# A change to a kernel

A Trainium2 kernel in raw Bass. Each change is traced through the code before it is run; then its result is given, and at the end why.

## The inputs

From the reference program:

~~~python
kernel_name = 'mk_gnn_resnorm_d1_gnn_r8_d344b7'
_drawn_inputs = setup_inputs
def setup_inputs(seed: int=0):
    np.random.seed(seed)
    _w = jnp.asarray
    def _rec_inputs():
        import jax
        import jax.numpy as jnp
        _gk = jax.random.key(seed)
        x = -0.000202 + 1 * jax.random.normal(jax.random.fold_in(_gk, 1), (6250, 128), jnp.float32)
        _s = jax.random.randint(jax.random.fold_in(_gk, 2), (50000,), 0, 6250, jnp.int32)
        _d = jax.random.randint(jax.random.fold_in(_gk, 3), (50000,), 0, 6250, jnp.int32)
        _loop = jnp.arange(6250, dtype=jnp.int32)
        src = jnp.concatenate([_s, _d, _loop])
        dst = jnp.concatenate([_d, _s, _loop])
        _o = jnp.argsort(dst, stable=True)
        src = src[_o]
        dst = dst[_o]
        edge_attr_128 = -6.74381e-05 + 0.999835 * jax.random.normal(jax.random.fold_in(_gk, 12), (106250, 128), jnp.float32)
        return (x, src, dst, edge_attr_128)
    x, src, dst, edge_attr_128 = _rec_inputs()
    def _L0_gnn_setup():
        import jax, jax.numpy as jnp
        import numpy as np
        N, E, D, L = (6250, 78125, 128, 2)
        NEG_SLOPE = 0.01
        def _segment_softmax(e, seg, num_segments):
            m = jax.ops.segment_max(e, seg, num_segments=num_segments)
            ex = jnp.exp(e - m[seg])
            s = jax.ops.segment_sum(ex, seg, num_segments=num_segments)
            return ex / s[seg]
        key = jax.random.key(seed)
        ks = jax.random.split(key, 8)
        s = 1.0 / np.sqrt(D)
        return {'x': jax.random.normal(ks[0], (N, D), jnp.float32), 'r_h': jax.random.normal(ks[1], (E, D), jnp.float32), 'src': jax.random.randint(ks[2], (E,), 0, N), 'dst': jax.random.randint(ks[3], (E,), 0, N), 'W': jax.random.normal(ks[4], (L, D, D), jnp.float32) * s, 'Wr': jax.random.normal(ks[5], (L, D, D), jnp.float32) * s, 'Att': jax.random.normal(ks[6], (L, 3 * D), jnp.float32) * s, 'Loop': jax.random.normal(ks[7], (L, D, D), jnp.float32) * s}
    _L0_gnn_all = _L0_gnn_setup()
    _L0_gnn_in = {k: v for k, v in _L0_gnn_all.items() if k in ('W', 'Wr', 'Att', 'Loop')}
    del _L0_gnn_all
    return {'x': x, 'src': src, 'dst': dst, 'edge_attr_128': edge_attr_128, 'L0_gnn_W': _L0_gnn_in['W'], 'L0_gnn_Wr': _L0_gnn_in['Wr'], 'L0_gnn_Att': _L0_gnn_in['Att'], 'L0_gnn_Loop': _L0_gnn_in['Loop']}
def setup_inputs(seed=0):
    import zlib
    import numpy as np
    out = dict(_drawn_inputs(seed))
    spreads = {}
    factors = {}
    for name, (base, spread) in spreads.items():
        noise = np.random.default_rng([zlib.crc32(name.encode()), seed]).standard_normal(out[name].shape)
        drawn = base * np.exp(spread * noise) if base else spread * noise
        out[name] = jnp.asarray(drawn.astype(out[name].dtype))
    for name, factor in factors.items():
        out[name] = (out[name] * factor).astype(out[name].dtype)
    return out
~~~

## The kernel

This version passes the check below. Parts that the changes do not touch are left out, as marked.

~~~python
from contextlib import ExitStack
import concourse.bass as bass
from concourse import mybir
F32 = mybir.dt.float32
I32 = mybir.dt.int32
ALU = mybir.AluOpType
ACT = mybir.ActivationFunctionType
AX = mybir.AxisListType
P = 128
D = 128
K = 13
RING = 4
PARTS = ((0, 7), (7, 11), (11, K))
NEG_SLOPE = 0.01
EPS = 1e-5
BIG = 1e30
TINY = 1e-30
C_ONE = 2 * D
C_HOT = C_ONE + 1
C_ROW = C_HOT + P
C_PITCH = C_ROW + 3
def gnn_program(nc, x, src, dst, dst_flat, edge_attr, weights, rel_weights, att, loop_weights, out, plan):
    N, E, G, L = plan["nodes"], plan["edges"], plan["groups"], plan["layers"]
    GROUP = K * P
    TURNS = G // RING
    FULL_TILES = E // P
    TILES = -(-E // P)
    BLOCKS = N // P + 1
    DUMP = BLOCKS * P
    hidden = nc.dram_tensor("hidden", (N + P, D), F32, kind="Internal").ap()
    row_masks = nc.dram_tensor("row_masks", (G, 4 * P), F32, kind="Internal").ap()
    node_sums = nc.dram_tensor("node_sums", (DUMP + P, C_HOT + 1), F32, kind="Internal").ap()
    with ExitStack() as ctx:
        def sb(name, shape, dt=F32):
            return ctx.enter_context(nc.sbuf_tensor(name, shape, dt))
        def psum(name):
            return ctx.enter_context(nc.psum_tensor(name, [P, 512], F32))
        def sem(name):
            return ctx.enter_context(nc.semaphore(name))
# ... lines 40 to 131 left out
        ps_col = psum("ps_col")
# ... lines 133 to 143 left out
        residual_loaded = [sem(f"residual_loaded{s}") for s in range(RING)]
        gathered = [[sem(f"gathered{s}_{part}") for part in range(len(PARTS))] for s in range(RING)]
        hot_made = sem("hot_made")
        window_turned = sem("window_turned")
# ... lines 148 to 159 left out
        drop_ready = sem("drop_ready")
        drop_made = sem("drop_made")
        alpha_made = sem("alpha_made")
        carry_made = sem("carry_made")
# ... lines 164 to 191 left out
        def node_table(l):
            return x if l == 0 else hidden
        def uses(l, turn):
            return l * TURNS + turn + 1
        def row_uses(l, turn, slot, short):
            extra = 1 if slot == (G - 1) % RING else 0
            return uses(l, turn) + l * extra + (extra if short else 0)
        TILE_STEPS = ("dst_float", "raw", "score", "spread_score", "spread_dst", "lay_out", "other_pen",
                      "same", "masked", "tile_peak", "new_peak", "lowered", "old_lowered", "repeats",
                      "alpha", "old_scale", "weigh", "add_up", "new_sums", "keep_peak", "is_repeat",
                      "dump_gap", "row_float", "row_int")
        BLOCK_STEPS = ("total", "inverse", "mean", "turn", "mean_turned", "window_turned", "product",
                       "relu", "stats", "aggregate", "log", "inv_std", "normalise")
        def tile_before(name, c):
            return len(TILE_STEPS) * (c - 1) + TILE_STEPS.index(name)
        def block_before(name, c):
            return len(BLOCK_STEPS) * (c - 1) + BLOCK_STEPS.index(name)
        def each_tile(eng, l, body):
            with eng.Fori(0, FULL_TILES) as tile:
                body(tile, l * TILES + tile + 1, False)
            if TILES > FULL_TILES:
                body(FULL_TILES, l * TILES + FULL_TILES + 1, True)
        def each_block(eng, l, body):
            with eng.Fori(0, BLOCKS) as blk:
                body(blk, l * BLOCKS + blk + 1)
        def by_path(eng, grouped, anything):
            eng.wait_ge(general_ready, 1)
            chosen = eng.value_load(general[0:1, 0:1], min_val=0, max_val=1)
            with eng.If(chosen > 0):
                anything()
            with eng.Else():
                grouped()
        HALF_A = 8
        EARLY = 3
        WARM = 3
        TURN_AT, FEATURES_AT, ROWS_AT, TURNED_AT = 4, 6, 9, 6
        def step_on(slot, turn, k):
            return (slot + k) % RING, turn + (slot + k) // RING
        def turns(eng, body):
            body(0, True, False)
            with eng.Fori(1, TURNS - 1) as turn:
                body(turn, False, False)
            body(TURNS - 1, False, True)
        DVE_ONES, DVE_DST = 8, 10
        DVE_TURNED = 17
        DVE_MASKS = 27
        DVE_ATT = 45
        DVE_ALL = 53
        SELECTORS = [(identity, 0, -1, 1.0), (shift_down, 1, -1, 1.0), (shift_up, -1, -1, 1.0),
# ... lines 241 to 243 left out
        def _(pool):
# ... lines 245 to 255 left out
            def gather(l, slot):
                for part, (t0, t1) in enumerate(PARTS):
                    for t in range(t0, t1):
                        nc.gpsimd.indirect_dma_start(
                            rows[:, slot, t, 0:D], None, node_table(l)[0:N, :],
                            bass.IndirectOffsetOnAxis(ap=src_idx[:, slot, t:t + 1], axis=0),
                        ).then_inc(gathered[slot][part], 16)
            for slot in range(RING):
                pool.wait_ge(idx_loaded[slot], 16)
# ... lines 265 to 269 left out
                    def body(turn, first, last):
                        for slot in range(RING):
                            if first and l == 0:
                                continue
                            n = l * G + RING * turn + slot + 1
                            pool.wait_ge(summed_up, n - RING)
                            pool.wait_ge(idx_loaded[slot], 16 * uses(l, turn))
                            pool.sem_inc(passed, 1)
                            gather(l, slot)
                    turns(pool, body)
            def anything():
                for slot in range(RING):
                    for part, (t0, t1) in enumerate(PARTS):
                        pool.wait_ge(gathered[slot][part], 16 * (t1 - t0))
                for l in range(L):
                    if l > 0:
                        pool.wait_ge(block_stored, 16 * BLOCKS * l)
                    pool.wait_ge(emptied, 16 * (BLOCKS + 1) * (l + 1))
                    table = node_table(l)[0:DUMP, :]
                    def body(tile, c, short):
                        pool.wait_ge(tile_loaded[l], 48 * (tile + 1))
                        pool.sem_inc(passed, 1)
                        for to, what, index in ((rows[:, 0, 0, 0:D], table, tile_src),
                                                (rows[:, 0, 0, C_HOT:C_ROW], table, tile_dst),
                                                (old_sums[:], node_sums, tile_dst)):
                            nc.gpsimd.indirect_dma_start(
                                to, None, what, bass.IndirectOffsetOnAxis(ap=index[:, 0:1], axis=0),
                            ).then_inc(tile_gathered[l], 16)
                        pool.wait_ge(tile_step, len(TILE_STEPS) * c)
                        pool.sem_inc(passed, 1)
                        nc.gpsimd.indirect_dma_start(
                            node_sums, bass.IndirectOffsetOnAxis(ap=sums_row[:, 0:1], axis=0),
                            new_sums[:], None).then_inc(tile_added, 16)
                    each_tile(pool, l, body)
            by_path(pool, grouped, anything)
        SELECTED = 2 * len(SELECTORS) + 2
        NW = 16 * 4
        @block.sync
        def _(sp):
            def load_edges(l, g, slot, n, short):
                sp.dma_start(src_idx[:, slot, :],
                             src[bass.ds(g, 1)].rearrange("o p t -> (o p) t")).then_inc(idx_loaded[slot], 16)
                if not short:
                    sp.dma_start(rows[:, slot, :, D:2 * D],
                                 edge_attr[bass.ds(g * GROUP, GROUP), :]
# ... lines 315 to 325 left out
            for slot in range(RING):
                load_edges(0, slot, slot, slot + 1, False)
            sp.dma_start(w_sb[:], weights.rearrange("l k n -> k l n")).then_inc(weights_loaded, 16)
            sp.dma_start(wr_sb[:], rel_weights.rearrange("l k n -> k l n")).then_inc(weights_loaded, 16)
# ... lines 330 to 334 left out
            def grouped():
                def store(l, g, slot, n):
                    b = slot % 2
                    at = sp.value_load(base_int[0:1, bass.ds(g, 1)] if not isinstance(g, int)
                                       else base_int[0:1, g:g + 1], min_val=0, max_val=N)
                    sp.wait_ge(result_made, n)
                    sp.sem_inc(passed, 1)
                    if not (isinstance(n, int) and n == 1):
                        sp.wait_ge(stored, 16 * (n - 1))
                    sp.sem_inc(passed, 1)
                    to = out if l == L - 1 else hidden
                    sp.dma_start(to[bass.ds(at, P), :], result[b][:]).then_inc(stored, 16)
                def load_masks(g, slot):
                    sp.dma_start(mask_row[0:1, slot, :],
                                 row_masks[bass.ds(g, 1), :]).then_inc(mask_loaded[slot], 16)
                def load_window(l, g, slot, n):
                    at = sp.value_load(base_int[0:1, bass.ds(g, 1)] if not isinstance(g, int)
                                       else base_int[0:1, g:g + 1], min_val=0, max_val=N)
                    sp.dma_start(window[:, slot, :],
                                 node_table(l)[bass.ds(at, P), :]).then_inc(window_loaded[slot], 16)
                    if not (isinstance(g, int) and g < RING):
                        store(l, g - RING, slot, n - RING)
                    if l == L - 1:
                        sp.dma_start(residual[:, slot, :], x[bass.ds(at, P), :]).then_inc(residual_loaded[slot], 16)
                for l in range(L):
                    def body(turn, first, last):
                        for slot in range(RING):
                            g = RING * turn + slot
                            n = l * G + g + 1
                            if not first:
                                sp.wait_ge(summed_up, n - RING)
                                sp.sem_inc(passed, 1)
                                load_edges(l, g, slot, n, last and slot == RING - 1)
                            elif l > 0:
                                sp.wait_ge(summed_up, n - RING)
                                load_edges(l, g, slot, n, False)
                                load_masks(g, slot)
                                store(l - 1, G - RING + slot, slot, n - RING)
                                continue
                            load_masks(g, slot)
                            load_window(l, g, slot, n)
                        if first and l > 0:
                            sp.wait_ge(stored, 16 * G * l)
                            for slot in range(RING):
                                load_window(l, slot, slot, l * G + slot + 1)
# ... lines 380 to 383 left out
            def anything():
                for slot in range(RING):
                    sp.wait_ge(rows_loaded[slot], 16)
                    for part, (t0, t1) in enumerate(PARTS):
                        sp.wait_ge(gathered[slot][part], 16 * (t1 - t0))
                flat = src.rearrange("g p (t o) -> (g p t) o", o=1)
                for l in range(L):
                    if l > 0:
                        sp.wait_ge(block_stored, 16 * BLOCKS * l)
                    with sp.Fori(0, BLOCKS + 1) as blk:
                        sp.dma_start(node_sums[bass.ds(blk * P, P), :], empty_sums[:]).then_inc(emptied, 16)
                    def load(tile, c, short):
                        wide_rows = E - FULL_TILES * P if short else P
                        sp.dma_start(tile_src[:], flat[bass.ds(tile * P, P), :]).then_inc(tile_loaded[l], 16)
                        sp.dma_start(tile_dst[:], dst_flat[bass.ds(tile * P, P), :]).then_inc(tile_loaded[l], 16)
                        sp.dma_start(rows[0:wide_rows, 0, 0, D:2 * D],
                                     edge_attr[bass.ds(tile * P, wide_rows), :]).then_inc(tile_loaded[l], 16)
                        sp.wait_ge(tile_added, 16 * c)
                        sp.sem_inc(passed, 1)
                    each_tile(sp, l, load)
                    def block_pass(blk, c):
                        at = bass.ds(blk * P, P)
                        sp.dma_start(old_sums[:], node_sums[at, :]).then_inc(block_loaded, 16)
                        sp.dma_start(window[:, 0, :], node_table(l)[at, :]).then_inc(block_loaded, 16)
                        sp.dma_start(residual[:, 0, :], x[at, :]).then_inc(block_loaded, 16)
                        sp.wait_ge(block_step, len(BLOCK_STEPS) * c)
                        sp.sem_inc(passed, 1)
                        to = out if l == L - 1 else hidden
                        sp.dma_start(to[at, :], result[0][:]).then_inc(block_stored, 16)
                        sp.wait_ge(block_stored, 16 * c)
                        sp.sem_inc(passed, 1)
# ... lines 415 to 417 left out
        def _(dve):
            made = [0]
            def step(ins):
                made[0] += 1
                ins.then_inc(dve_made, 1)
                dve.wait_ge(dve_made, made[0])
            V = nc.vector
# ... lines 425 to 479 left out
                for c in range(3):
                    ins = V.tensor_scalar(att_wide[:, l, c, :], ones[:], att_sb[:, 3 * l + c:3 * l + c + 1],
                                          None, ALU.mult)
            step(ins)
            assert made[0] == DVE_ATT
            dve.wait_ge(pe_made, 2)
            step(V.tensor_copy(w_turned[:], ps_turn[:, 0:L * D].rearrange("p (l d) -> p l d", l=L)))
            step(V.tensor_copy(wr_turned[:], ps_turn[:, L * D:2 * L * D].rearrange("p (l d) -> p l d", l=L)))
            dve.wait_ge(pe_made, 3)
            for l in range(L):
                V.tensor_copy(w_loop[:, l, :], ps_sum[l][:, 0:D])
                V.memset(ps_score[l][:, C_ONE:C_ONE + 1], 0.0)
                ins = V.tensor_scalar(dst_wide[:, l, :], ones[:], ps_out[:, l:l + 1], None, ALU.mult)
            step(ins)
            step(V.tensor_reduce(fault_row[:], ps_col[0:1, 0:4], AX.X, ALU.max))
            step(V.tensor_scalar(fault_row[:], fault_row[:], 1.0, None, ALU.min))
            step(V.tensor_scalar(below[:], column[:], partition[:, 0:1], None, ALU.is_lt))
            step(V.memset(empty_sums[:], 0.0))
            step(V.memset(empty_sums[:, C_HOT:C_HOT + 1], -BIG))
            V.tensor_copy(general[:], fault_row[:]).then_inc(general_ready, 1)
            assert made[0] == DVE_ALL, made[0]
            def grouped():
                def hots(slot, turn, tiles):
                    for t in tiles:
                        g = RING * turn + slot
                        at = rel[:, bass.ds(g, 1), t:t + 1].rearrange("p o t -> p (o t)")
                        ins = V.tensor_scalar(rows[:, slot, t, C_HOT:C_ROW], column[:], at, None, ALU.is_equal)
                    ins.then_inc(hot_made, 1)
                def score_group(l, turn, slot, short, before_row):
                    g = RING * turn + slot
                    n = l * G + g + 1
                    b = slot % 2
                    next_slot, next_turn = step_on(slot, turn, 1)
                    dve.wait_ge(hot_made, 2 * n)
                    dve.wait_ge(rows_loaded[slot], 16 * row_uses(l, turn, slot, short))
                    dve.wait_ge(dst_scored, n)
                    for part, (t0, t1) in enumerate(PARTS):
                        dve.wait_ge(gathered[slot][part], 16 * (t1 - t0) * uses(l, turn))
                        for t in range(t0, t1):
                            ins = V.tensor_tensor_reduce(products[:, t, :], rows[:, slot, t, 0:C_ROW],
                                                         ps_score[b][:, 0:C_ROW], 1.0, 0.0, ALU.mult,
                                                         ALU.add, score_raw[:, b, t:t + 1])
                    ins.then_inc(raw_made, 1)
                    dve.wait_ge(raw_made, n)
                    V.scalar_tensor_tensor(score[:, b, :], score_raw[:, b, :], NEG_SLOPE,
                                           score_raw[:, b, :], ALU.mult, ALU.max).then_inc(score_made, 1)
                    dve.wait_ge(score_made, n)
                    fwd_pen = step_pen[:, bass.ds(g, 1), 0:K].rearrange("p o t -> p (o t)")
                    bwd_pen = back_pen[:, bass.ds(g, 1), :].rearrange("p o t -> p (o t)")
                    V.tensor_tensor_scan(run_fwd[:, b, :], fwd_pen, score[:, b, :], -BIG, ALU.add, ALU.max)
                    V.tensor_tensor_scan(run_bwd[:, b, ::-1], bwd_pen, score[:, b, ::-1], -BIG,
                                         ALU.add, ALU.max).then_inc(runs_made, 1)
                    if not short:
                        if not (l == 0 and isinstance(g, int) and g + 1 < RING):
                            dve.wait_ge(summed_up, n + 1 - RING)
                        hots(next_slot, next_turn, range(HALF_A))
                    before_row()
                    dve.wait_ge(row_ready, n)
                    V.tensor_tensor_scan(carried[0:1, b, 0:P], mask_row[0:1, slot, P:2 * P],
                                         ps_row[0:1, 0:P], -BIG, ALU.add, ALU.max)
                    V.tensor_tensor_scan(carried[0:1, b, 2 * P - 1:P - 1:-1],
                                         mask_row[0:1, slot, 4 * P - 1:3 * P - 1:-1],
                                         ps_col[0:1, 2 * P - 1:P - 1:-1], -BIG,
                                         ALU.add, ALU.max).then_inc(carried_made, 1)
                    if not short:
                        hots(next_slot, next_turn, range(HALF_A, K))
                    dve.wait_ge(runs_made, n)
                    V.tensor_tensor(peak_a[:, b, :], run_fwd[:, b, :], run_bwd[:, b, :],
                                    ALU.max).then_inc(peak_a_made, 1)
                    dve.wait_ge(peak_a_made, n)
                    dve.wait_ge(col_ready, n)
                    head = head_pen[:, bass.ds(g, 1), :].rearrange("p o t -> p (o t)")
                    tail = tail_pen[:, bass.ds(g, 1), :].rearrange("p o t -> p (o t)")
                    V.scalar_tensor_tensor(peak_b[:, b, :], head, ps_col[:, 0:1], peak_a[:, b, :],
                                           ALU.add, ALU.max).then_inc(peak_b_made, 1)
                    dve.wait_ge(peak_b_made, n)
                    V.scalar_tensor_tensor(peak[:, b, :], tail, ps_col[:, 1:2], peak_b[:, b, :],
                                           ALU.add, ALU.max).then_inc(peak_made, 1)
                    dve.wait_ge(peak_made, n)
                    V.tensor_tensor(lowered[:, b, :], score[:, b, :], peak[:, b, :],
                                    ALU.subtract).then_inc(lowered_made, 1)
                    dve.wait_ge(drop_ready, n)
                    V.tensor_scalar(drop[:, b:b + 1], ps_col[:, 2:3], 0.0, None,
                                    ALU.min).then_inc(drop_made, 1)
                def inverse_total(n, b):
                    dve.wait_ge(summed_up, n)
                    V.tensor_scalar(total[:, b:b + 1], ps_sum[b][:, C_ONE:C_ONE + 1], TINY, None,
                                    ALU.max).then_inc(total_made, 1)
                    dve.wait_ge(total_made, n)
                    V.reciprocal(inv_total[:, b:b + 1], total[:, b:b + 1]).then_inc(inv_total_made, 1)
                def residual_sum(l, turn, slot):
                    b = slot % 2
                    m = RING * turn + slot + 1
                    dve.wait_ge(out_ready, l * G + m)
                    dve.wait_ge(residual_loaded[slot], 16 * (turn + 1))
                    V.scalar_tensor_tensor(summed[b][:], ps_out[:, 0:D], 0.0, residual[:, slot, :],
                                           ALU.max, ALU.add).then_inc(summed_made, 1)
                    dve.wait_ge(summed_made, m)
                    V.bn_stats(stats[:, b, :], summed[b][:]).then_inc(stats_made, 1)
                    dve.wait_ge(stats_made, m)
                    dve.sem_inc(passed, 1)
                    V.bn_aggr(mean_var[:, b, :], stats[:, b, :]).then_inc(mean_var_made, 1)
                def normalise(l, turn, slot):
                    b = slot % 2
                    m = RING * turn + slot + 1
                    dve.wait_ge(inv_std_made, m)
                    if not (isinstance(m, int) and m <= 2):
                        dve.wait_ge(stored, 16 * (l * G + m - 2))
                    V.tensor_scalar(result[b][:], summed[b][:], mean_var[:, b, 0:1], inv_std[:, b:b + 1],
                                    ALU.subtract, ALU.mult).then_inc(result_made, 1)
                def nothing():
                    pass
                for l in range(L):
                    if l > 0:
                        dve.wait_ge(summed_up, l * G - RING + 1)
                    hots(0, 0, range(HALF_A))
                    hots(0, 0, range(HALF_A, K))
                    score_group(l, 0, 0, False, nothing)
                    def body(turn, first, last):
                        for slot in range(RING):
                            n = l * G + RING * turn + slot + 1
                            has_before = not (first and slot == 0)
                            before = step_on(slot, turn, -1)
                            if has_before:
                                inverse_total(n - 1, 1 - slot % 2)
                            late = has_before and l == L - 1
                            if not (last and slot == RING - 1):
                                after, after_turn = step_on(slot, turn, 1)
                                score_group(l, after_turn, after, last and slot == RING - 2,
                                            (lambda: residual_sum(l, before[1], before[0])) if late else nothing)
                            elif late:
                                residual_sum(l, before[1], before[0])
                            if late:
                                normalise(l, before[1], before[0])
                    turns(dve, body)
                    inverse_total((l + 1) * G, (G - 1) % 2)
                    if l == L - 1:
                        residual_sum(l, TURNS - 1, RING - 1)
                        normalise(l, TURNS - 1, RING - 1)
            def anything():
                col = {n: tile_work[:, i:i + 1] for i, n in enumerate(
                    ("raw", "score", "tile_peak", "new_peak", "lowered", "old_lowered", "repeats",
                     "alpha", "old_scale", "is_repeat", "dump_gap", "row_float"))}
                for l in range(L):
                    dve.wait_ge(score_ready, l + 1)
                    def tile_pass(tile, c, short):
                        dve.wait_ge(tile_loaded[l], 48 * (tile + 1))
                        V.tensor_copy(tile_dst_f[:], tile_dst[:]).then_inc(tile_step, 1)
                        dve.wait_ge(tile_gathered[l], 48 * (tile + 1))
                        dve.wait_ge(tile_step, tile_before("raw", c))
                        V.tensor_tensor_reduce(products[:, 0, :], rows[:, 0, 0, 0:C_ROW], ps_score[0][:, 0:C_ROW],
                                               1.0, 0.0, ALU.mult, ALU.add, col["raw"]).then_inc(tile_step, 1)
                        dve.wait_ge(tile_step, tile_before("score", c))
                        V.scalar_tensor_tensor(col["score"], col["raw"], NEG_SLOPE, col["raw"],
                                               ALU.mult, ALU.max).then_inc(tile_step, 1)
                        dve.wait_ge(tile_step, tile_before("spread_score", c))
                        V.tensor_scalar(spread[:, 0, :], ones[:], col["score"], None,
                                        ALU.mult).then_inc(tile_step, 1)
                        dve.wait_ge(tile_step, tile_before("spread_dst", c))
                        V.tensor_scalar(spread[:, 1, :], ones[:], tile_dst_f[:], None,
# ... lines 640 to 704 left out
        def _(pe):
            T = nc.tensor
            pe.wait_ge(selectors, SELECTED)
            pe.wait_ge(dve_made, DVE_DST)
            T.matmul(ps_row[:, 0:G], from_first[:], dst_f[:, :, 0], start=True, stop=True)
            T.transpose(ps_out[0:G, 0:P], dst_f[:, :, 0], identity[:])
            T.transpose(ps_out[0:G, P:2 * P], dst_f[:, :, K - 1], identity[:])
            T.transpose(ps_out[0:G, 2 * P:3 * P], last_before[:], identity[:]).then_inc(pe_made, 1)
            pe.wait_ge(weights_loaded, NW)
            for l in range(L):
                T.transpose(ps_turn[:, l * D:(l + 1) * D], w_sb[:, l, :], identity[:])
            for l in range(L):
                ins = T.transpose(ps_turn[:, (L + l) * D:(L + l + 1) * D], wr_sb[:, l, :], identity[:])
            ins.then_inc(pe_made, 1)
            pe.wait_ge(dve_made, DVE_ATT + 2)
            for l in range(L):
                T.matmul(ps_sum[l][:, 0:D], w_turned[:, l, :], loop_sb[:, l, :], start=True, stop=True)
                T.matmul(ps_out[:, l:l + 1], w_turned[:, l, :], att_sb[:, 3 * l + 1:3 * l + 2], start=True, stop=True)
            T.matmul(ps_col[0:1, 0:4], ones[:, 0:1], faults[:], start=True, stop=True).then_inc(pe_made, 1)
            pe.wait_ge(dve_made, DVE_ALL)
            def score_vectors(l):
                for b in range(2):
                    T.matmul(ps_score[b][:, 0:D], att_wide[:, l, 0, :], w_turned[:, l, :], start=True, stop=True)
                    T.matmul(ps_score[b][:, D:2 * D], att_wide[:, l, 2, :], wr_turned[:, l, :],
                             start=True, stop=True)
            def grouped():
                def turn_window(l, turn, slot):
                    pe.wait_ge(window_loaded[slot], 16 * uses(l, turn))
                    T.transpose(ps_turn[:, 2 * D:3 * D], window[:, slot, :], identity[:]).then_inc(window_turned, 1)
                def score_window(l, slot, n):
                    pe.wait_ge(window_t_made, n)
                    T.matmul(ps_score[slot % 2][:, C_HOT:C_ROW], dst_wide[:, l, :], window_t[:, slot, :],
                             start=True, stop=True).then_inc(dst_scored, 1)
                def turn_means(n):
                    pe.wait_ge(mean_made, n)
                    for h in range(2):
                        ins = T.transpose(ps_turn[:, h * D:(h + 1) * D], mean_rows[:, h * D:(h + 1) * D],
                                          identity[:])
                    ins.then_inc(mean_turned, 1)
                def next_features(l, slot, n):
                    pe.wait_ge(mean_t_made, n)
                    T.matmul(ps_out[:, 0:D], window_t[:, slot, :], w_loop[:, l, :], start=True, stop=False)
                    T.matmul(ps_out[:, 0:D], mean_t[:, 0:D], w_sb[:, l, :], start=False, stop=False)
                    T.matmul(ps_out[:, 0:D], mean_t[:, D:2 * D], wr_sb[:, l, :],
                             start=False, stop=True).then_inc(out_ready, 1)
                def lay_rows(l, turn, slot, n, start):
                    b = slot % 2
                    pe.wait_ge(mask_loaded[slot], 16 * uses(l, turn))
                    if not start:
                        T.matmul(ps_row[0:1, 0:P], peak[:, 1 - b, K - 1:K], last_to_first[:],
                                 start=True, stop=False)
                    T.matmul(ps_row[0:1, 0:P], ones[0:1, 0:1], mask_row[0:1, slot, 0:P],
                             start=start, stop=False)
                    T.matmul(ps_col[0:1, P:2 * P], ones[0:1, 0:1], mask_row[0:1, slot, 2 * P:3 * P],
                             start=True, stop=False)
                    pe.wait_ge(runs_made, n)
                    T.matmul(ps_row[0:1, 0:P], run_fwd[:, b, K - 1:K], shift_down[:], start=False, stop=True)
                    T.matmul(ps_col[0:1, P:2 * P], run_bwd[:, b, 0:1], shift_up[:],
                             start=False, stop=True).then_inc(row_ready, 1)
                def back_to_columns(slot, n):
                    b = slot % 2
                    pe.wait_ge(carried_made, n)
                    for c in range(2):
                        ins = T.matmul(ps_col[:, c:c + 1], carried[0:1, b, c * P:(c + 1) * P],
                                       ones[0:1, 0:1], start=True, stop=True)
                    ins.then_inc(col_ready, 1)
                def peak_rise(slot, n, start):
                    b = slot % 2
                    pe.wait_ge(peak_made, n)
                    if not start:
                        T.matmul(ps_col[:, 2:3], from_last[:], peak[:, 1 - b, K - 1:K], start=True, stop=False)
                    T.matmul(ps_col[:, 2:3], minus_first[:], peak[:, b, 0:1],
                             start=start, stop=True).then_inc(drop_ready, 1)
                def add_edges(slot, n, tiles, alone=False):
                    b = slot % 2
                    for t in tiles:
                        pe.wait_ge(weighted_made, K * (n - 1) + t + 1)
                        ins = T.matmul(ps_sum[b][:, 0:C_HOT], weighted[:, b, t, :],
                                       rows[:, slot, t, 0:C_HOT], start=t == 0,
                                       stop=alone and t == K - 1)
                    return ins
                def add_carried(slot, n):
                    b = slot % 2
                    pe.wait_ge(carry_made, n)
                    pe.wait_ge(sums_made, n - 1)
                    return T.matmul(ps_sum[b][:, 0:C_HOT], carry_m[b][:], sums[1 - b][:],
                                    start=False, stop=True)
                def keep_warm(products):
                    for _ in range(products):
                        T.matmul(ps_row[:, 2 * P:4 * P], identity[:], w_sb[:, 0:2, :], start=True, stop=True)
                for l in range(L):
# ... lines 796 to 804 left out
                    def body(turn, first, last):
                        for slot in range(RING):
                            n = l * G + RING * turn + slot + 1
                            has_before = not (first and slot == 0)
                            has_after = not (last and slot == RING - 1)
                            has_window = not (last and slot >= RING - 2)
                            after, after_turn = step_on(slot, turn, 1)
                            window_slot, window_turn = step_on(slot, turn, 2)
                            before = step_on(slot, turn, -1)[0]
                            add_edges(slot, n, range(0, TURN_AT))
                            if has_before:
                                turn_means(n - 1)
                            add_edges(slot, n, range(TURN_AT, FEATURES_AT))
                            if has_before:
                                next_features(l, before, n - 1)
                            rows_at = K - 1 if last and slot == RING - 2 else ROWS_AT
                            add_edges(slot, n, range(FEATURES_AT, rows_at))
                            if has_after:
                                lay_rows(l, after_turn, after, n + 1, False)
                            ins = add_edges(slot, n, range(rows_at, K), not has_before)
                            if has_before:
                                ins = add_carried(slot, n)
                            ins.then_inc(summed_up, 1)
                            if has_after:
                                back_to_columns(after, n + 1)
                            if has_window:
                                turn_window(l, window_turn, window_slot)
                            if has_after:
                                peak_rise(after, n + 1, False)
                            if has_window:
                                score_window(l, window_slot, n + 2)
                            if not (last and slot >= RING - 2):
                                keep_warm(WARM)
                    turns(pe, body)
                    turn_means((l + 1) * G)
                    next_features(l, RING - 1, (l + 1) * G)
            def anything():
                for l in range(L):
                    if l > 0:
                        pe.wait_ge(block_step, len(BLOCK_STEPS) * BLOCKS * l)
                    score_vectors(l)
                    T.matmul(ps_score[0][:, C_HOT:C_ROW], att_wide[:, l, 1, :], w_turned[:, l, :],
                             start=True, stop=True).then_inc(score_ready, 1)
                    def tile_pass(tile, c, short):
                        pe.wait_ge(tile_step, tile_before("lay_out", c))
                        T.matmul(ps_row[:, 0:P], spread[:, 0, :], identity[:], start=True, stop=True)
                        T.matmul(ps_row[:, P:2 * P], spread[:, 1, :], identity[:],
                                 start=True, stop=True).then_inc(tile_step, 1)
                        pe.wait_ge(tile_step, tile_before("add_up", c))
                        T.matmul(ps_sum[0][:, 0:C_HOT], same[:], tile_rows[:],
                                 start=True, stop=True).then_inc(tile_step, 1)
                    each_tile(pe, l, tile_pass)
                    def block_pass(blk, c):
                        pe.wait_ge(block_step, block_before("turn", c))
                        for h in range(2):
                            T.transpose(ps_turn[:, h * D:(h + 1) * D], mean_rows[:, h * D:(h + 1) * D],
                                        identity[:])
                        T.transpose(ps_turn[:, 2 * D:3 * D], window[:, 0, :], identity[:]).then_inc(block_step, 1)
                        pe.wait_ge(block_step, block_before("product", c))
                        T.matmul(ps_out[:, 0:D], window_t[:, 0, :], w_loop[:, l, :], start=True, stop=False)
                        T.matmul(ps_out[:, 0:D], mean_t[:, 0:D], w_sb[:, l, :], start=False, stop=False)
                        T.matmul(ps_out[:, 0:D], mean_t[:, D:2 * D], wr_sb[:, l, :],
                                 start=False, stop=True).then_inc(block_step, 1)
                    each_block(pe, l, block_pass)
            by_path(pe, grouped, anything)
        @block.scalar
        def _(act):
            A = nc.scalar
            act.wait_ge(dve_made, DVE_ALL)
            nc.scalar.preload_act_table_set("natural_log_exp_and_others")
            def grouped():
                def window_copy(slot, n):
                    act.wait_ge(window_turned, n)
                    A.activation(window_t[:, slot, :], ps_turn[:, 2 * D:3 * D],
                                 ACT.Copy).then_inc(window_t_made, 1)
                def averages(n, b):
                    act.wait_ge(inv_total_made, n)
                    A.activation(mean_rows[:], ps_sum[b][:, 0:2 * D], ACT.Copy,
                                 scale=inv_total[:, b:b + 1]).then_inc(mean_made, 1)
                    A.activation(sums[b][:], ps_sum[b][:, 0:C_HOT], ACT.Copy).then_inc(sums_made, 1)
                def averages_turned(n):
                    act.wait_ge(mean_turned, n)
                    A.activation(mean_t[:], ps_turn[:, 0:2 * D], ACT.Copy).then_inc(mean_t_made, 1)
                def output(l, n, b):
                    if l < L - 1:
                        act.wait_ge(out_ready, n)
                        if not (isinstance(n, int) and n <= 2):
                            act.wait_ge(stored, 16 * (n - 2))
                        A.activation(result[b][:], ps_out[:, 0:D], ACT.Relu).then_inc(result_made, 1)
                    else:
                        m = n - l * G
                        act.wait_ge(mean_var_made, m)
                        A.activation(log_var[:, b:b + 1], mean_var[:, b, 1:2], ACT.Ln,
                                     bias=eps[:]).then_inc(log_var_made, 1)
                        act.wait_ge(log_var_made, m)
                        A.activation(inv_std[:, b:b + 1], log_var[:, b:b + 1], ACT.Exp,
                                     scale=-0.5).then_inc(inv_std_made, 1)
                def weigh(slot, n, tiles):
                    b = slot % 2
                    act.wait_ge(alpha_made, n)
                    for t in tiles:
                        A.activation(weighted[:, b, t, :], rows[:, slot, t, C_HOT:C_ROW], ACT.Copy,
                                     scale=alpha[:, b, t:t + 1]).then_inc(weighted_made, 1)
                def exps(g, slot, n):
                    b = slot % 2
                    act.wait_ge(lowered_made, n)
                    A.activation(alpha[:, b, :], lowered[:, b, :], ACT.Exp).then_inc(alpha_made, 1)
                    weigh(slot, n, range(0, EARLY))
                    act.wait_ge(drop_made, n)
                    A.activation(carry_m[b][:, 0:1], drop[:, b:b + 1], ACT.Exp,
                                 bias=carry_pen[:, bass.ds(g, 1)]).then_inc(carry_made, 1)
                for l in range(L):
                    n = l * G + 1
                    window_copy(0, n)
                    window_copy(1, n + 1)
                    exps(0, 0, n)
                    def body(turn, first, last):
                        for slot in range(RING):
                            g = RING * turn + slot
                            n = l * G + g + 1
                            has_before = not (first and slot == 0)
                            if has_before:
                                averages(n - 1, 1 - slot % 2)
                            weigh(slot, n, range(EARLY, TURNED_AT))
                            if has_before:
                                averages_turned(n - 1)
                            weigh(slot, n, range(TURNED_AT, K))
                            if has_before:
                                output(l, n - 1, 1 - slot % 2)
                            if not (last and slot >= RING - 2):
                                window_copy((slot + 2) % RING, n + 2)
                            if not (last and slot == RING - 1):
                                exps(g + 1, (slot + 1) % RING, n + 1)
                    turns(act, body)
                    averages((l + 1) * G, (G - 1) % 2)
                    averages_turned((l + 1) * G)
                    output(l, (l + 1) * G, (G - 1) % 2)
            def anything():
                alpha_col, old_scale = tile_work[:, 7:8], tile_work[:, 8:9]
                for l in range(L):
                    def tile_pass(tile, c, short):
                        act.wait_ge(tile_step, tile_before("alpha", c))
                        A.activation(alpha_col, tile_work[:, 4:5], ACT.Exp).then_inc(tile_step, 1)
                        act.wait_ge(tile_step, tile_before("old_scale", c))
                        A.activation(old_scale, tile_work[:, 5:6], ACT.Exp).then_inc(tile_step, 1)
                        act.wait_ge(tile_step, tile_before("weigh", c))
                        A.activation(tile_rows[:], rows[:, 0, 0, 0:C_HOT], ACT.Copy,
                                     scale=alpha_col).then_inc(tile_step, 1)
                    each_tile(act, l, tile_pass)
                    def block_pass(blk, c):
                        act.wait_ge(block_step, block_before("mean", c))
                        A.activation(mean_rows[:], old_sums[:, 0:2 * D], ACT.Copy,
                                     scale=inv_total[:, 0:1]).then_inc(block_step, 1)
                        act.wait_ge(block_step, block_before("mean_turned", c))
                        A.activation(mean_t[:], ps_turn[:, 0:2 * D], ACT.Copy).then_inc(block_step, 1)
                        act.wait_ge(block_step, block_before("window_turned", c))
                        A.activation(window_t[:, 0, :], ps_turn[:, 2 * D:3 * D], ACT.Copy).then_inc(block_step, 1)
                        if l == L - 1:
                            act.wait_ge(block_step, block_before("log", c))
                            A.activation(log_var[:, 0:1], mean_var[:, 0, 1:2], ACT.Ln,
                                         bias=eps[:]).then_inc(block_step, 1)
# ... lines 966 to 970 left out
_IN = ("x", "src", "dst", "edge_attr_128", "L0_gnn_W", "L0_gnn_Wr", "L0_gnn_Att", "L0_gnn_Loop")
def kernel(**inputs):
# ... lines 973 to 992 left out
    }
    nc = bacc.Bacc("TRN2", target_bir_lowering=False, num_devices=1)
    args = [nc.dram_tensor(n, a.shape, mybir.dt.from_np(a.dtype), kind="ExternalInput").ap()
            for n, a in arrays.items()]
    out = nc.dram_tensor("out", (nodes + P, D), F32, kind="ExternalOutput").ap()
# ... lines 998 to 1001 left out
~~~

## The check

Each version is built for the chip and then run in the instruction-level simulator with its race detector on. The run must end, and the outputs must be finite and agree with the reference within bounds. A version can fail by a data race, a semaphore race, a deadlock, NaN or inf, wrong values, a read of memory that it has not written, or a refusal by the build. The simulator fills memory that was never written with NaN and refuses most reads of bytes that still belong to an earlier tile.

## Change 1, to the kernel above

~~~diff
--- before.py
+++ after.py
@@ -505,7 +505,7 @@
                         at = rel[:, bass.ds(g, 1), t:t + 1].rearrange("p o t -> p (o t)")
                         ins = V.tensor_scalar(rows[:, slot, t, C_HOT:C_ROW], column[:], at, None, ALU.is_equal)
                     ins.then_inc(hot_made, 1)
-                def score_group(l, turn, slot, short, before_row):
+                def score_group(l, turn, slot, short, after_part, before_row):
                     g = RING * turn + slot
                     n = l * G + g + 1
                     b = slot % 2
@@ -519,6 +519,8 @@
                             ins = V.tensor_tensor_reduce(products[:, t, :], rows[:, slot, t, 0:C_ROW],
                                                          ps_score[b][:, 0:C_ROW], 1.0, 0.0, ALU.mult,
                                                          ALU.add, score_raw[:, b, t:t + 1])
+                        if part == 0:
+                            after_part()
                     ins.then_inc(raw_made, 1)
                     dve.wait_ge(raw_made, n)
                     V.scalar_tensor_tensor(score[:, b, :], score_raw[:, b, :], NEG_SLOPE,
@@ -558,6 +560,7 @@
                     dve.wait_ge(peak_made, n)
                     V.tensor_tensor(lowered[:, b, :], score[:, b, :], peak[:, b, :],
                                     ALU.subtract).then_inc(lowered_made, 1)
+                def carried_drop(n, b):
                     dve.wait_ge(drop_ready, n)
                     V.tensor_scalar(drop[:, b:b + 1], ps_col[:, 2:3], 0.0, None,
                                     ALU.min).then_inc(drop_made, 1)
@@ -594,7 +597,7 @@
                         dve.wait_ge(summed_up, l * G - RING + 1)
                     hots(0, 0, range(HALF_A))
                     hots(0, 0, range(HALF_A, K))
-                    score_group(l, 0, 0, False, nothing)
+                    score_group(l, 0, 0, False, nothing, nothing)
                     def body(turn, first, last):
                         for slot in range(RING):
                             n = l * G + RING * turn + slot + 1
@@ -606,9 +609,12 @@
                             if not (last and slot == RING - 1):
                                 after, after_turn = step_on(slot, turn, 1)
                                 score_group(l, after_turn, after, last and slot == RING - 2,
+                                            lambda: carried_drop(n, slot % 2),
                                             (lambda: residual_sum(l, before[1], before[0])) if late else nothing)
-                            elif late:
-                                residual_sum(l, before[1], before[0])
+                            else:
+                                carried_drop(n, slot % 2)
+                                if late:
+                                    residual_sum(l, before[1], before[0])
                             if late:
                                 normalise(l, before[1], before[0])
                     turns(dve, body)
@@ -905,11 +911,12 @@
                     for t in tiles:
                         A.activation(weighted[:, b, t, :], rows[:, slot, t, C_HOT:C_ROW], ACT.Copy,
                                      scale=alpha[:, b, t:t + 1]).then_inc(weighted_made, 1)
-                def exps(g, slot, n):
+                def exps(slot, n):
                     b = slot % 2
                     act.wait_ge(lowered_made, n)
                     A.activation(alpha[:, b, :], lowered[:, b, :], ACT.Exp).then_inc(alpha_made, 1)
                     weigh(slot, n, range(0, EARLY))
+                def carried_weight(g, n, b):
                     act.wait_ge(drop_made, n)
                     A.activation(carry_m[b][:, 0:1], drop[:, b:b + 1], ACT.Exp,
                                  bias=carry_pen[:, bass.ds(g, 1)]).then_inc(carry_made, 1)
@@ -917,7 +924,7 @@
                     n = l * G + 1
                     window_copy(0, n)
                     window_copy(1, n + 1)
-                    exps(0, 0, n)
+                    exps(0, n)
                     def body(turn, first, last):
                         for slot in range(RING):
                             g = RING * turn + slot
@@ -929,12 +936,13 @@
                             if has_before:
                                 averages_turned(n - 1)
                             weigh(slot, n, range(TURNED_AT, K))
+                            carried_weight(g, n, slot % 2)
                             if has_before:
                                 output(l, n - 1, 1 - slot % 2)
                             if not (last and slot >= RING - 2):
                                 window_copy((slot + 2) % RING, n + 2)
                             if not (last and slot == RING - 1):
-                                exps(g + 1, (slot + 1) % RING, n + 1)
+                                exps((slot + 1) % RING, n + 1)
                     turns(act, body)
                     averages((l + 1) * G, (G - 1) % 2)
                     averages_turned((l + 1) * G)
~~~

### Trace

**Step 1. The diff, hunk by hunk.**
- `score_group` gains a parameter `after_part`.
- Inside the PARTS loop `if part == 0: after_part()` runs after the first seven `tensor_tensor_reduce` instructions.
- The three lines that wait `drop_ready`, read `ps_col[:, 2:3]`, write `drop[:, b:b + 1]` and increment `drop_made` become `carried_drop(n, b)`.
- The first call of a layer passes `nothing` twice.
- The body passes `lambda: carried_drop(n, slot % 2)`, and on the last slot calls it directly.
- `exps` loses `g` and its tail. The tail becomes `carried_weight(g, n, b)`: wait `drop_made`, read `drop`, write `carry_m[b][:, 0:1]`, increment `carry_made`.
- The first `exps` call follows. In the ACT body `carried_weight` comes after `weigh(slot, n, range(TURNED_AT, K))`.

**Step 2. Names, indices and counts.** In the body `n = l * G + RING * turn + slot + 1`, so `slot % 2` is the parity of group n itself. The lambda is called inside `score_group` before `n` or `slot` changes, so late binding does no harm. With l = 0 and slot 0, the prologue scores group 1. The body at n = 1 scores group 2 and, after its tiles 0 to 6, drops group 1 with b = 0. A middle trip with slot 3 scores slot 0 of the next turn and drops n with b = 1. The last trip drops G through the `else`. Each group is dropped once, in order, so `drop_made` still reaches n at group n. On ACT, `carried_weight(g, n, slot % 2)` runs once per trip, and `carry_pen` uses `g` of group n, as `exps(g + 1, ...)` did one trip earlier. Indices agree.

**Step 3. Can it hang?** DVE at group n waits `drop_ready` n inside the scoring of n + 1. PE issues `peak_rise(after, n + 1, False)` one trip earlier than the group it serves, so group n's rise comes in PE trip n − 1 and needs only `peak_made` n, which DVE gave in `score_group` of n. `dst_scored` n + 1, awaited at the top of `score_group`, comes from `score_window(l, window_slot, n + 2)` in that same PE trip, behind the rise. ACT then waits `drop_made` n after its thirteen weights, and PE waits `carry_made` n in `add_carried`. DVE reaches the drop of n without needing `summed_up` n: it has needed only `summed_up` n − 1 for `inverse_total(n - 1, ...)` and the loads of n + 1, which wait an older `summed_up`. No cycle appears.

**Step 4. The `drop` and `carry_m` slots.** DVE writes `drop` column b for n while ACT may read it for n − 2? ACT's read for n − 2 gives `carry_made` n − 2, which PE waits before `summed_up` n − 2 in trips that have a predecessor. DVE has passed `inverse_total` for that group before it. For group 1, with no `add_carried`, ACT's `carried_weight` of group 1 precedes its weights of group 2, which PE needs for `summed_up` 2, awaited by DVE before the drop of 3. Closed. `carry_m[b]` is read by PE for n − 2 before `summed_up` n − 2. ACT reaches the write of n after `inv_total_made` n − 1, later than that. Closed too.

**Step 5. The moved PSUM read.** The new read of `ps_col[:, 2:3]` is by DVE, on all partitions. Which PE writes to `ps_col` follow the rise of n?
- In PE trip n, `lay_rows(l, after_turn, after, n + 1, False)` begins its writes to `ps_col` with a mask product: `T.matmul(ps_col[0:1, P:2 * P], ones[0:1, 0:1], mask_row[0:1, slot, 2 * P:3 * P], start=True, stop=False)`. It comes before `pe.wait_ge(runs_made, n)`.
- The `run_bwd` product waits `runs_made` n + 1, which DVE gives after the drop of n.
- `back_to_columns` waits `carried_made` n + 1, also after the drop.

So only the mask product is in question. `psum("ps_col")` is `[P, 512]` in F32, 2 KiB per partition: one bank. Columns 2 and 128 to 255 share it, and partition 0 is in quadrant 0 of both accesses.

**Step 6. What ordered that pair before?** In the old `exps`, ACT gave weights 0 to 2 (`EARLY = 3`), then waited `drop_made` n, and only afterwards, in trip n, gave weights 3 to 12. PE, before `lay_rows`, runs `add_edges` for tiles 0 to 8 (`ROWS_AT` 9), waiting `weighted_made` up to `K * (n - 1) + 9`. The fourth weight therefore implied that the drop read had finished. That was the chain from DVE read to PE write.

After the change, ACT waits `drop_made` n only behind weight 12. Weights 0 to 8 of group n need `alpha_made` n, which follows `lowered_made` n, given by DVE at the end of `score_group` of n and before the drop. Nothing in those nine weights waits for the drop.

**Step 7. Does any other wait of PE trip n restore it?** For n = 6, the order on PE ahead of the mask product is:
- `weighted_made` 65 + 9 = 74: no drop, by step 6.
- `turn_means(5)`: `mean_made` 5, from ACT after `inv_total_made` 5. DVE computes it in `inverse_total(5, ...)`, ahead of `score_group` of 7 and so ahead of the drop of 6.
- `next_features`: `mean_t_made` 5, from ACT between weights of group 6, still ahead of `carried_weight` of 6.
- `mask_loaded[slot]` for group 7: SP's load was released by `summed_up` 3.

ACT's `output(l, n - 1, ...)`, which on the last layer waits `mean_var_made`, comes after `carried_weight`, so it adds nothing earlier. In the final turn's slot 2, `rows_at` is 12, still short of any drop wait. Nothing orders the drop read of 6 and the mask product of 7.

DVE meanwhile has seven `tensor_tensor_reduce` instructions over 385 columns ahead of the drop, so its read is later than before, and the PE write is free to land before, during or after it.

**Step 8. Does it matter that the bytes differ?** The values in column 2 survive: `start=True` clears bits, not data, and the drop would read the right number. But the Trainium skill's PSUM page says that TensorE writing and VectorE reading one bank and quadrant at once is a collision even at disjoint columns, with wrong read data, and that guarding must be by bank and quadrant rather than address. That is an unordered pair under this rule.

**Step 9. Remaining places.** The SBUF operand `drop` and the ACT `bias` column are unchanged in form. The drop inserted on DVE between `tensor_tensor_reduce` instructions shares no output with them, and the final `raw_made` increment stays on `ins` of the last tile. The general path does not use the moved code. The left-out start of PE's grouped loop presumably issues the first rise, but the race arises in the printed body.

**Step 10. Weighing.** Indices, counts and progress hold. The one fault is the lost chain through weight 3: DVE's `ps_col[:, 2:3]` read for group n against PE's mask product into `ps_col[0:1, P:2 * P]` for group n + 1, one bank and quadrant, ordered by no semaphore. The forecast is a data race in the form of a PSUM bank conflict. The remaining doubt is whether the check sees a pair with disjoint columns; if it does not, the values would come out right.

Verdict before the run: it fails with a data race (chance of passing: 22 in 100).

### Result

The version failed with a data race.

~~~text
PsumBankConflict: PSUM bank conflict (core 0): PE WRITE(ps_col) and the earlier DVE READ(ps_col) both use PSUM bank 7, partitions 0-31, and nothing orders them: the earlier instruction is DVE instruction #140 and engine PE is only synchronized with DVE instructions through #125.
Prior Instruction I-3089 : DVE TensorScalarPtr wait:S[drop_ready]>=1 out=[dt.float32@drop_set:[[2, 128], [1, 1]]] in=[dt.float32@ps_col_set+2:[[512, 128], [1, 1]], 0] op0=AluOpType.min reverse0=False op1=AluOpType.bypass reverse1=False apply_transpose=False is_tensor_scalar_addr=False is_scalar_tensor_tensor=False is_tensor_tensor_scan=False negate_second_output=False  update:S[drop_made]++1
Current Instruction I-5534 :  PE Matmult out=[dt.float32@ps_col_set+128:[[512, 1], [1, 128]]] in=[dt.float32@mask_row_set+768:[[2048, 1], [1, 128]], dt.float32@ones_set:[[128, 1], [1, 1]]] start_tensor_calc=True stop_tensor_calc=False tile_size=(32, 32) tile_position=(0, 0) 
~~~

## Trying a fix

Steps 5 to 7 found this fault. DVE instruction #140, waiting `drop_ready` 1, reads `ps_col` column 2; PE's mask product at column 128 shares bank 7, partitions 0-31. PE is synchronized only through #125. Waiting `runs_made` before that product covers every group's preceding drop.

~~~diff
--- before.py
+++ after.py
@@ -762,7 +762,7 @@
                     T.matmul(ps_row[0:1, 0:P], ones[0:1, 0:1], mask_row[0:1, slot, 0:P],
                              start=start, stop=False)
+                    pe.wait_ge(runs_made, n)
                     T.matmul(ps_col[0:1, P:2 * P], ones[0:1, 0:1], mask_row[0:1, slot, 2 * P:3 * P],
                              start=True, stop=False)
-                    pe.wait_ge(runs_made, n)
                     T.matmul(ps_row[0:1, 0:P], run_fwd[:, b, K - 1:K], shift_down[:], start=False, stop=True)
                     T.matmul(ps_col[0:1, P:2 * P], run_bwd[:, b, 0:1], shift_up[:],
~~~

DVE gives `runs_made` n after the drop of n - 1, so the mask product now follows that read. PE already waited for the same count two products later, before giving any signal, so no deadlock or count change arises. The accumulation order within each output is kept. The later peak write still follows its `drop_ready` wait, and `drop` reuse remains ordered. The left-out PE prologue leaves a small risk. Chance of passing: 92 in 100.

The patched version passed the check.

The run confirms that the check finds nothing else; the patched version was not run on a chip. The patch cures the fault and keeps the moved drop. It orders slightly more than the drop needs, giving up the mask product's start ahead of the scans. The forecast's "two products later" is wrong: `pe.wait_ge(runs_made, n)` stood directly behind that product. The start of PE's grouped loop is left out, so what it calls there cannot be checked against the printed lines.

## Why change 1 failed

The deciding rule, from the Trainium skill's page on PSUM, is bank by quadrant, not address: two engines need an order between them even at disjoint columns. Before the change the order came indirectly, from the `drop_made` wait in `exps` ahead of the fourth weight, which PE awaited in `add_edges` before `lay_rows`. A chip would be harmed if the two overlapped: the page gives `PSUM_COLLISION` and wrong read data.

The trace in hindsight. Steps 5 to 7 decided it and hold. The trace worked group 6 against 7, while the message shows the first instance, group 1 against 2. The recounts hold: `13 * 5 + 9` = 74, and `C_ROW` = 385.

Step 9 guessed that the left-out start of PE's loop issues the first rise; the reported DVE read, waiting `drop_ready`>=1, does belong to group 1. The first run settles the doubt of step 10: the checker objects to disjoint columns in one bank and quadrant. Step 5 had already noted that `runs_made` of the next group follows the drop, which is the order that the patched version uses.

To carry over. When a wait is moved later on one engine, list what its old place ordered indirectly through later increments, then check each PSUM access that it covered against the other engines' accesses by bank and quadrant, not by column.
